# A change to a kernel

A Trainium2 kernel in raw Bass. Each change is traced through the code before it is run; then its result is given, and at the end why.

## The inputs

From the reference program:

~~~python
kernel_name = 'mk_sandwich_d1_jaxref_r4_44d4f3'
~~~

The reference program's inputs, by name, type and shape:

~~~text
L0_attn_hidden_states: float32 [2, 1024, 512]
L0_attn_Wq: float32 [512, 512]
L0_attn_bq: float32 [512]
L0_attn_Wk: float32 [512, 512]
L0_attn_bk: float32 [512]
L0_attn_Wv: float32 [512, 512]
L0_attn_bv: float32 [512]
L0_ffn_Wg: float32 [512, 8]
L0_ffn_W1: float32 [8, 512, 704]
L0_ffn_W3: float32 [8, 512, 704]
L0_ffn_W2: float32 [8, 704, 512]
L0_ffn_sw1: float32 [512, 704]
L0_ffn_sw3: float32 [512, 704]
L0_ffn_sw2: float32 [704, 512]
~~~

## The kernel

This version passes the check below. Parts that the changes do not touch are left out, as marked.

~~~python
from contextlib import ExitStack
import concourse.bass as bass
from concourse import mybir
ALU = mybir.AluOpType
ACT = mybir.ActivationFunctionType
AXX = mybir.AxisListType.X
F32 = mybir.dt.float32
F32R = mybir.dt.float32r
BF16 = mybir.dt.bfloat16
U32 = mybir.dt.uint32
P = 128
T = 2048
SEQ = 1024
D = 512
HEADS = 16
HD = 32
NB = 8
E = 8
H = 704
# ... lines 20 to 24 left out
FAR_ROW = 1048576.0
VW = 2 * HD + 4
OB = 64
# ... lines 28 to 39 left out
        self.busy = [list(first) for _ in bufs]
        self.slots = slots
    def take(self, at=None):
        if at is None:
            self.n += 1
        i = self.n % len(self.bufs) if at is None else at
        free, self.busy[i] = self.busy[i], []
        return i, self.bufs[i], free
class Queues:
# ... lines 49 to 52 left out
    def do(self, e, fn, after=(), mark=True):
        inc = None
        out = None
        if mark:
            self.count[e] += 1
            inc = (self.sem[e], 1)
            out = Mark(self.sem[e], self.count[e])
        self.q[e].append((tuple(after), fn, inc))
        return out
    def dma(self, e, slot, fn, after=()):
        m = slot.next()
        self.q[e].append((tuple(after), fn, (slot.sem, 16)))
        return m
    def emit(self, e, eng):
        reached = {}
        for after, fn, inc in self.q[e]:
            need = {}
            for m in after:
                if m is not None and m.count > need.get(id(m.sem), (0, None))[0]:
# ... lines 72 to 79 left out
def sandwich(nc, x, wq, bq, wk, bk, wv, bv, wg, w1, w3, w2, s1, s3, s2, out):
# ... lines 81 to 85 left out
    qtok = nc.dram_tensor("scr_qtok", (T, D), F32, kind="Internal").ap()
    ctxd = nc.dram_tensor("scr_ctx", (T, D), F32, kind="Internal").ap()
    x1d = nc.dram_tensor("scr_x1", (T, D), F32, kind="Internal").ap()
# ... lines 89 to 92 left out
    qrows = qtok.rearrange("t (h d) -> (t h) d", d=HD)
    crows = ctxd.rearrange("t (h d) -> (t h) d", d=HD)
    with ExitStack() as top:
        sems = {e: top.enter_context(nc.semaphore(f"s_{e}")) for e in ("pe", "dve", "act", "pool")}
        Q = Queues(sems)
        do, dma = Q.do, Q.dma
# ... lines 99 to 101 left out
        def sb(stack, name, shape, dt=F32):
            return stack.enter_context(nc.sbuf_tensor(name, shape, dt))
        banks = [top.enter_context(nc.psum_tensor(f"bank{i}", [P, 512], F32)) for i in range(4)]
        wide = top.enter_context(nc.psum_tensor("wide", [P, 1024], F32))
        wide2 = top.enter_context(nc.psum_tensor("wide2", [P, 1024], F32))
        banks += [wide2[:, 0:512], wide2[:, 512:1024]]
        def f(ap):
            return ap.bitcast(F32)
        def copy(e, dst, src, after):
            if e == "act":
                return do(e, lambda g: g.activation(dst, src, ACT.Copy), after)
            return do(e, lambda g: g.tensor_copy(dst, src), after)
        def tt(dst, a, b, op, after, e="dve"):
            return do(e, lambda g: g.tensor_tensor(dst, a, b, op), after)
        def ts(dst, a, s1_, s2_, op0, op1, after, e="dve"):
            if op1 is None:
                return do(e, lambda g: g.tensor_scalar(dst, a, s1_, None, op0), after)
            return do(e, lambda g: g.tensor_scalar(dst, a, s1_, s2_, op0, op1), after)
# ... lines 120 to 123 left out
        def mm(ps, a, b, start, stop, after=(), mark=False):
            return do("pe", lambda g: g.matmul(ps, a, b, start=start, stop=stop, skip_group_check=True),
                      after, mark=mark)
        def tr(ps, a, idn, after=(), mark=False):
            return do("pe", lambda g: g.transpose(ps, a, idn), after, mark=mark)
        def split(hi, lo, src, e_hi, after):
            a = copy(e_hi, hi, src, after)
            b = tt(lo, src, f(hi), ALU.subtract, list(after) + [a])
            return [a, b]
        ident = sb(top, "ident", [P, P])
# ... lines 134 to 140 left out
        FG = sb(top, "FG", [P, 16], U32)
        GK = sb(top, "GK", [P, 16])
        GC = sb(top, "GC", [P, 16, HD])
# ... lines 144 to 148 left out
        STC = Ring([sb(top, f"STC{i}", [P, 16]) for i in range(4)])
        early = ExitStack()
        tri = sb(early, "tri", [P, P])
        sel = sb(early, "sel", [P, 4, 16])
        bqk = sb(early, "bqk", [P, 2, 4])
        bvb = sb(early, "bvb", [P, D])
        IG = sb(early, "IG", [P, 2, 8], U32)
# ... lines 156 to 161 stand in the diff
        MR = Ring([sb(early, f"MR{i}", [NB, P], F32R) for i in range(4)])
        W_ = Ring([wide, wide2])
        k0 = do("pool", lambda g: g.memset(ident[:, :], 0.0))
        m_id = do("pool", lambda g: g.affine_select(out=ident[:, :], in_=ident[:, :], compare_op=ALU.not_equal,
# ... lines 166 to 171 stand in the diff
        m_tri = do("pool", lambda g: g.tensor_copy(trib[:, :], tri[:, :]), [k0])
        m_ones = do("pool", lambda g: g.memset(onesb[:, :], 1.0))
        k0 = do("pool", lambda g: g.memset(sel[:, :, :], 1.0))
        k0 = do("pool", lambda g: g.affine_select(out=sel[:, :, :], in_=sel[:, :, :], compare_op=ALU.is_ge, fill=0.0,
                                                  base=0, pattern=[[128, 4], [-32, 16]], channel_multiplier=1), [k0])
        m_sel = do("pool", lambda g: g.affine_select(out=sel[:, :, :], in_=sel[:, :, :], compare_op=ALU.is_ge,
                                                     fill=0.0, base=31, pattern=[[-128, 4], [32, 16]],
                                                     channel_multiplier=-1), [k0])
        for i in range(E):
            do("pool", lambda g, i=i: g.memset(wt8[:, i:i + 1], float(E - i)))
            m_e = do("pool", lambda g, i=i: g.memset(e256[:, i:i + 1], float(CAP * i)))
        m_cst = m_e
        NRM = [sb(early, f"NRM{b}", [16, SEQ]) for b in range(2)]
# ... lines 185 to 193 stand in the diff
        for b in KS0:
            k0 = do("pool", lambda g, b=b: g.memset(f(b[96:97, :]), -1.0), [k0])
            m_krow.append(k0)
        m_vzero = []
        for b in VS0:
            do("pool", lambda g, b=b: g.memset(b[64:128, 0, :], 0.0), [k0])
            k0 = do("pool", lambda g, b=b: g.memset(b[0:64, 8, :], 0.0), [k0])
            m_vzero.append(k0)
# ... lines 202 to 207 stand in the diff
        m_bias = Mark(cs.sem, 64)
        m_wg = []
        def load_bias():
            dma("sp", cs, lambda g: g.dma_start(bqk[:, 0, :], bq.rearrange("(c p) -> p c", p=P),
                                                allow_slow_non_contiguous=True))
            dma("sp", cs, lambda g: g.dma_start(bqk[:, 1, :], bk.rearrange("(c p) -> p c", p=P),
                                                allow_slow_non_contiguous=True))
            dma("sp", cs, lambda g: g.dma_start(bvb[:, :], bv.partition_broadcast(P)))
            dma("sp", cs, lambda g: g.dma_start(wgs[:, :, :], wg.rearrange("(k p) e -> p k e", p=P)))
        def norm_scale(src, st, after):
            a = do("dve", lambda g: g.bn_stats(st[:, 8:14], src), after)
            a = do("dve", lambda g: g.bn_aggr(st[:, 0:2], st[:, 8:14]), [a])
            a = ts(st[:, 3:4], st[:, 1:2], EPS, None, ALU.add, None, [a])
            return do("pool", lambda g: g.tensor_tensor(st[:, 2:3], st[:, 3:4], mhalf[:, :], ALU.pow), [a, m_half])
        def product3(ps, lh, ll, rh, rl, start, stop, after=(), mark=False):
            mm(ps, lh, rh, start, False, after)
            mm(ps, lh, rl, False, False)
            return mm(ps, ll, rh, False, stop, mark=mark)
# ... lines 226 to 231 left out
        def load_13(j, g):
            v1, v3 = [a.rearrange("(k p) n -> p k n", p=P) for a in jobs[j][0:2]]
            after, busy13[g] = busy13[g], []
            c0, c1 = 256 * g, min(256 * g + 256, H)
            dma("sp", s13[g], lambda e: e.dma_start(rb[:, :, c0:c1], v1[:, :, c0:c1]), after)
            if g == 2:
                dma("sp", s13[g], lambda e: e.dma_start(rb[:, :, H:H + 64], v3[:, :, 640:H]), after)
            c3 = min(c1, 640)
            m13[j, g] = dma("sp", s13[g], lambda e: e.dma_start(rb[:, :, H + 64 + c0:H + 64 + c3], v3[:, :, c0:c3]),
                            after)
        def load_2(j, g):
            a2_ = jobs[j][2]
            after, busy2[g] = busy2[g], []
            if g < 2:
                m2[j, g] = dma("sp", sr2[g], lambda e: e.dma_start(
                    r2[:, 2 * g:2 * g + 2, :], a2_[256 * g:256 * g + 256, :].rearrange("(m p) n -> p m n", p=P)), after)
                return
            dma("sp", sr2[g], lambda e: e.dma_start(r2[:, 4, :], a2_[512:640, :]), after)
            for r in (slice(0, 64), slice(64, P)):
                m2[j, g] = dma("sp", sr2[g], lambda e, r=r: e.dma_start(r2[r, 5, :], a2_[640:H, :]), after)
        QS = Ring(QS0, [slot() for _ in QS0])
        KS = Ring(KS0, [slot() for _ in KS0])
        VS = Ring(VS0, [slot() for _ in VS0])
# ... lines 255 to 267 stand in the diff
            toks = slice(b * SEQ, (b + 1) * SEQ)
            rows = slice(h * HD, (h + 1) * HD)
            qi, qb, qfree = QS.take()
            ki, kb, kfree = KS.take()
            for part, l in enumerate((0, 1, 1)):
                mq = dma("sp", QS.slots[qi], lambda g, part=part, l=l: g.dma_start(
                    f(qb[32 * part:32 * part + 32, :]), qd[l, rows, toks]), qfree + list(after))
            for part, l in enumerate((0, 1, 0)):
                mk = dma("sp", KS.slots[ki], lambda g, part=part, l=l: g.dma_start(
                    f(kb[32 * part:32 * part + 32, :]), kd[l, rows, toks]), kfree + list(after))
            heads[n] = dict(qi=qi, q=qb, ki=ki, k=kb, mq=mq, mk=mk)
        def load_v(m, after=()):
            b, q4 = divmod(m, 4)
            vi, vb, vfree = VS.take()
            t0 = b * SEQ
            fr = vfree + list(after)
            cols = slice(q4 * 2 * VW, (q4 + 1) * 2 * VW)
            s = VS.slots[vi]
            dma("sp", s, lambda g: g.dma_start(vb[0:64, 0, :], vd[t0:t0 + 64, cols]), fr)
            dma("sp", s, lambda g: g.dma_start(
                vb[:, 1:8, :], vd[t0 + 64:t0 + 960, cols].rearrange("(j p) c -> p j c", p=P)), fr)
            mv = dma("sp", s, lambda g: g.dma_start(vb[64:128, 8, :], vd[t0 + 960:t0 + SEQ, cols]), fr)
            vq[m] = dict(i=vi, v=vb, m=mv)
        row_slots = [slot() for _ in range(6)]
        def row_max(n, u, at=None):
            hd = heads[n]
            wi, wb, wfree = W_.take(at)
            if u == 0:
                hd["mi"], hd["mx"], hd["mfree"] = MX.take()
                hd["mfree"].append(m_mxz)
            mx, mfree = hd["mx"], hd["mfree"]
            for a in range(4):
                i = 4 * u + a
                lo, hi = max(0, 128 * i - 64), min(SEQ, 128 * i + 192)
                c0 = a * 256 + (64 if i == 0 else 0)
                m_s = mm(wb[:, c0:c0 + hi - lo], hd["q"][0:96, i * P:(i + 1) * P], hd["k"][0:96, lo:hi],
                         True, True, [hd["mq"], hd["mk"]] + wfree, mark=(a == 3))
            if u == 0:
                a1 = red(mx[:, 0:1], wb[:, 64:256], ALU.max, [m_s] + mfree)
                a2 = red(mx[:, 1:4], wb[:, 256:1024].rearrange("p (a c) -> p a c", a=3), ALU.max, [m_s])
            else:
                a1 = red(mx[:, 4:7], wb[:, 0:768].rearrange("p (a c) -> p a c", a=3), ALU.max, [m_s])
                a2 = red(mx[:, 7:8], wb[:, 768:960], ALU.max, [m_s])
            W_.busy[wi].append(a2)
            hd["m_mx"] = a2
        def row_shift(n, ring, at=None):
            hd = heads[n]
            ti, tb, tfree = ring.take(at)
            m_t = tr(tb[0:72, 0:P], hd["mx"][:, :], ident[:, :], [hd["m_mx"], m_id] + tfree, mark=True)
            MX.busy[hd["mi"]].append(m_t)
            ri, rw, rfree = MR.take()
            m_c = copy("act", rw[:, :], tb[0:NB, 0:P], [m_t] + rfree)
            ring.busy[ti].append(m_c)
            qb = hd["q"]
            hd["m_row"] = dma("sp", row_slots[hd["qi"]], lambda g: g.dma_start(
                f(qb[96:97, :]).rearrange("o (b q) -> o b q", q=P), f(rw[:, :])), [m_c])
            MR.busy[ri].append(hd["m_row"])
        with ExitStack() as st:
            vtr = Ring([sb(st, f"vt{i}", [P, HEADS // 2, VW]) for i in range(2)], [slot(), slot()])
            hl = Ring([sb(st, f"hl{i}", [P, 2, 512], F32R) for i in range(4)], [slot() for _ in range(4)])
            qtr = Ring([sb(st, f"qt{i}", [P, 512]) for i in range(2)], [slot(), slot()])
# ... lines 329 to 392 left out
            def ln_turn(t):
# ... lines 394 to 399 left out
                ti, tb, tfree = tp.take()
                for k in range(4):
                    m_t = tr(tb[:, k * P:(k + 1) * P], d["h"][:, k * P:(k + 1) * P], ident[:, :],
# ... lines 403 to 414 left out
            def proj_group(g4):
# ... lines 416 to 419 left out
                late = []
# ... lines 421 to 431 left out
                def rows_of_q(j):
                    def run():
                        ti, tb, tfree = qtp.take()
                        for c in range(4):
                            m_t = tr(tb[:, c * P:(c + 1) * P], qs[c][1][:, j * P:(j + 1) * P], ident[:, :],
                                     tfree + [qs[c][2]], mark=(c == 3))
                        bi, bb, bfree = qtr.take()
                        m_c = copy("act", bb[:, :], tb[:, :], [m_t] + bfree)
                        qtp.busy[ti].append(m_c)
                        r0 = tok + j * P
                        m_s = dma("sp", qtr.slots[bi], lambda g: g.dma_start(qtok[r0:r0 + P, :], bb[:, :]), [m_c])
# ... lines 443 to 448 left out
                for n in range(2):
                    for c in range(4):
# ... lines 451 to 465 left out
                        m_s = dma("sp", hl.slots[li], lambda g, dst=dst, lb=lb: g.dma_start(
# ... lines 467 to 496 left out
                for j in range(4):
                    pi, pb, pfree = pj.take()
                    for k in range(4):
                        m_p = product3(pb[:, :], HTb[:, 0, k, j * P:(j + 1) * P], HTb[:, 1, k, j * P:(j + 1) * P],
                                       WHL[2][0][:, k, :], WHL[2][1][:, k, :], k == 0, k == 3,
                                       pfree + ready + m_w[2, 3], mark=(k == 3))
                    while late:
                        late.pop(0)()
                    vi, vb, vfree = vtr.take()
                    m_v = tt(vb[:, :, 1:2 * HD + 1], pb[:, :].rearrange("p (h d) -> p h d", d=2 * HD),
                             bvb[:, :].rearrange("p (h d) -> p h d", d=2 * HD), ALU.add, [m_p, m_bias] + vfree)
# ... lines 508 to 510 left out
                    m_s = dma("sp", vtr.slots[vi], lambda g, dst=dst, vb=vb: g.dma_start(
                        dst, vb[:, :, :].rearrange("p h d -> p (h d)")), [m_v, m_vone])
                    vtr.busy[vi].append(m_s)
                    vstore.append(m_s)
                    if g4 == 3:
                        if j == 3:
                            fence_ps.extend([m_p, m_v, Q_last(Q, "act")])
                        first_maxima(j, m_keys)
                HT.busy[hti].append(m_p)
            def first_maxima(at, m_keys):
                if at == -2:
                    W_.busy[1] = tp.busy[0] + tp.busy[1]
                if at < 0:
                    row_max(0, at + 2, 1)
                if at == 0:
                    row_shift(0, W_, 1)
# ... lines 527 to 531 left out
                    for i in (2, 3):
                        m_krow.append(do("pool", lambda g, b=KS.bufs[i]: g.memset(f(b[96:97, :]), -1.0),
                                         [m_keys, Q_last(Q, "pool")]))
                    load_head(2, kv_b0)
                if at == 1:
                    W_.busy[0] = qtp.busy[0] + m_nrm[-1:]
                    row_max(1, 0, 1)
                if at == 2:
                    row_max(1, 1, 0)
                    load_head(3, kv_b0)
                if at == 3:
                    row_shift(1, W_, 1)
            tk = [{} for _ in range(2)]
            def topk_part(b, r, part):
                N_, V_, I_ = NRM[b], TV[b], TI[b]
                prev = [tk[b]["m"]] if r + part else list(m_nrm[2 * b:2 * b + 2])
                v8 = V_[:, 8 * r:8 * r + 8]
                i8 = I_[:, 8 * r:8 * r + 8]
                if part == 0:
                    m = do("dve", lambda g: g.max(v8, N_[:, :]), prev)
                elif part == 1:
# ... lines 553 to 555 left out
                tk[b]["m"] = m
            def topk_round(b, r):
                for part in range(3 if r < 7 else 2):
                    topk_part(b, r, part)
            def topk_step(u):
                if u % 2 == 0 and 18 <= u < 34:
                    topk_round(0, (u - 18) // 2)
                if u == 34:
                    topk_ids(0)
# ... lines 565 to 574 stand in the diff
                a2 = ts(E_[:, 1, :], F_[:, :], float(SEQ - 1), FAR_ROW, ALU.is_equal, ALU.mult, [a])
                a3 = do("dve", lambda g: g.memset(E_[:, :, 62:64], 0.0), [a1, a2])
                for r in range(2):
                    af = ts(D_[:, r, :], F_[:, :], float(HEADS), RC[:, b:b + 1], ALU.mult, ALU.add, [a, m_rc])
                s_ = tt(S_f[:, 0, :], D_[:, 0, :], E_[:, 0, :], ALU.add, [a3, af])
                s_ = tt(S_f[:, 0, :], S_f[:, 0, :], E_[:, 1, :], ALU.add, [s_])
                s_ = copy("dve", S_f[:, 1, :], S_f[:, 0, :], [s_])
                tk[b]["ids"] = (af, s_)
            def topk_rows(b, tb, tfree):
                D_, S_f = FD[b], FS[b]
                af, s_ = tk[b]["ids"]
                tr(tb[:, 0:16], D_[:, :, :].rearrange("p a b -> p (a b)"), ident[0:16, 0:16], [af] + tfree)
                m_t = tr(tb[:, 16:32], S_f[:, :, :].rearrange("p a b -> p (a b)"), ident[0:16, 0:16], [s_], mark=True)
                for o, dst in ((0, IG), (16, ISC)):
                    v = tb[:, o:o + 16].rearrange("p (g s) -> p g s", s=2)
                    for s in range(2):
                        m = copy("dve", dst[64 * s:64 * s + 64, b, :], v[64 * s:64 * s + 64, :, s], [m_t])
                m_ig[b] = m
                return m
            qt_b0, kv_b0, fence_ps = [], [], []
# ... lines 595 to 598 left out
            for g4 in range(4):
                proj_group(g4)
                if g4 == 1:
                    qt_b0 += qtstore
                    kv_b0 += qkstore + vstore
            m_zero = stores[0]
            fence = fence_ps + [m_ig[0], m_zero]
# ... lines 606 to 612 left out
        def load_tile(t):
            ci, cb, cf = CX.take()
            xi, xb, xf_ = XX.take()
            mc = dma("sp", CX.slots[ci], lambda g: g.dma_start(cb[:, :], ctxd[t * P:(t + 1) * P, :]),
                     cf + ctx_ready[t // 8])
            mx_ = dma("sp", XX.slots[xi], lambda g: g.dma_start(xb[:, :], xf[t * P:(t + 1) * P, :]), xf_)
            loads[t] = (ci, cb, mc, xi, xb, mx_)
        hs = {}
        def h_mean(t):
# ... lines 622 to 625 left out
            hs[t] = dict(si=si, sb=sb_, m_r=norm_scale(cb[:, :], sb_, [mc] + sf))
        def h_x1(t):
# ... lines 628 to 630 left out
            m_n = ts(cb[:, :], cb[:, :], sb_[:, 0:1], sb_[:, 2:3], ALU.subtract, ALU.mult, [d["m_r"]])
            m_x1 = tt(xb[:, :], xb[:, :], cb[:, :], ALU.add, [m_n, mx_], e="pool")
            CX.busy[ci].append(m_x1)
            m_s = dma("sp", x1_slots[t % 4], lambda g: g.dma_start(x1d[t * P:(t + 1) * P, :], xb[:, :]),
                      [m_x1] + ([x1_marks[t - 4]] if t >= 4 else []))
            x1_marks.append(m_s)
            XX.busy[xi].append(m_s)
            d["m_x1"] = m_x1
        def h_mean2(t):
            d = hs[t]
            d["m_r"] = norm_scale(loads[t][4][:, :], d["sb"], [d["m_x1"]])
        with ExitStack() as st:
            def ring(name, n, shape, dt=F32, slots=False, first=fence_ps):
                return Ring([sb(st, f"{name}{i}", shape, dt) for i in range(n)],
                            [slot() for _ in range(n)] if slots else None, first=first)
            for r, shape, n, dt in ((QS, [97, SEQ], 6, F32R), (KS, [97, SEQ], 6, F32R), (VS, [P, 9, 2 * VW], 2, F32)):
                for i in range(len(r.bufs), n):
                    r.bufs.append(sb(st, f"late{next(names)}", shape, dt))
                    r.busy.append(list(fence))
                    r.slots.append(slot())
            CT = ring("CT", 2, [P, NB, P], slots=True, first=fence)
            PT = ring("PT", 6, [P, 512])
            PTG = ring("PTG", 3, [P, 512])
            RS = ring("RS", 2, [P, NB])
# ... lines 655 to 662 stand in the diff
            m_krows = {i: m for i, m in enumerate(m_krow)}
            def late_rows():
                k0 = Q_last(Q, "pool")
                for i in range(len(m_krow), len(KS.bufs)):
                    k0 = do("pool", lambda g, b=KS.bufs[i]: g.memset(f(b[96:97, :]), -1.0), begun + [k0])
                    m_krows[i] = k0
                for b in VS.bufs[len(m_vzero):]:
# ... lines 670 to 695 stand in the diff
                     ((3, 256, 0, 256), (7, 768, 256, 512)),
                     ((0, 0, 0, 128), (8, 896, 384, 512), (4, 384, 128, 384)))
            def local_scores(n, u):
                hd = heads[n]
                si, sbk, sfree = ST_.take()
                q, k = hd["q"], hd["k"]
                after = [hd["mq"], hd["mk"], hd["m_row"], m_krows[hd["ki"]]] + sfree
                for t, q0, c0, c1 in UNITS[u]:
                    k0 = min(max(0, 128 * t - 64), SEQ - P)
                    m_s = mm(sbk[:, c0:c1], k[0:97, k0:k0 + P], q[0:97, q0:q0 + c1 - c0], True, True, after,
                             mark=(t, q0, c0, c1) == UNITS[u][-1])
                if u == 3:
                    QS.busy[hd["qi"]].append(m_s)
                    KS.busy[hd["ki"]].append(m_s)
                pi, pt, pfree = PT.take()
                m_e = act(pt[:, :], sbk[:, :], ACT.Exp, [m_s] + pfree, scale=SCALE)
                ST_.busy[si].append(m_e)
                hd["pt", u] = (pi, pt, m_e)
            def local_values(n, u):
                hd = heads[n]
                V = vq[n // 4]
                v0 = (n % 4) // 2 * VW + (HD + 1) * (n % 2)
                pi, pt, m_e = hd["pt", u]
                if u == 0:
                    hd["oi"], hd["o"], hd["ofree"] = O_.take()
                ob = hd["o"]
                after = [m_e, V["m"], m_vzero[V["i"]]] + hd["ofree"]
                parts = [(t, q0, c0, c1) for t, q0, c0, c1 in UNITS[u] if t != 4]
                if u == 3:
                    parts += [(4, 384, 128, 256), (4, 512, 256, 384)]
                for n_, (t, q0, c0, c1) in enumerate(parts):
                    row, col = OB * (q0 // 512), q0 % 512
                    m_o = mm(ob[row:row + HD + 1, col:col + c1 - c0], V["v"][:, t, v0:v0 + HD + 1], pt[:, c0:c1],
                             u == 0, u == 3, after, mark=(n_ == len(parts) - 1))
                PT.busy[pi].append(m_o)
                if u == 3:
                    si, os, sfree = OS.take()
                    m_c = copy("act", os[0:OB + HD + 1, :], ob[0:OB + HD + 1, :], [m_o] + sfree)
                    hd["out"] = (si, os, m_c)
            def local_turn(n):
                hd = heads[n]
                si, os, m_c = hd["out"]
                for a in range(4):
                    m_t = tr(hd["o"][:, a * P:a * P + OB + HD + 1], os[0:OB + HD + 1, a * P:(a + 1) * P],
                             ident[0:OB + HD + 1, 0:OB + HD + 1], [m_c, m_id], mark=(a == 3))
                OS.busy[si].append(m_t)
                hd["m_t"] = m_t
            def local_finish(n):
                hd = heads[n]
                m, j = divmod(n, 4)
                ob = hd["o"][:, :].rearrange("p (a g c) -> p g a c", g=2, c=OB)
                c_s, c_v = (0, 1) if n % 2 == 0 else (HD, 0)
# ... lines 748 to 752 left out
                m_r = do("dve", lambda g: g.reciprocal(r4, ob[:, :, :, c_s]), [hd["m_t"]] + rfree)
                m_f = tt(cb[:, :, j * HD:(j + 1) * HD].rearrange("p (g a) d -> p g a d", g=2), ob[:, :, :, c_v:c_v + HD],
                         r4.unsqueeze(3).broadcast_to([P, 2, 4, HD]), ALU.mult, [m_r] + cfree)
                RS.busy[ri].append(m_f)
                O_.busy[hd["oi"]].append(m_f)
                if j == 3:
                    b, q4 = divmod(m, 4)
                    mk = dma("sp", CT.slots[ci], lambda g: g.dma_start(
                        ctxd[b * SEQ:(b + 1) * SEQ, q4 * P:(q4 + 1) * P].rearrange("(a p) c -> p a c", p=P),
                        cb[:, :, :]), [m_f])
                    CT.busy[ci].append(mk)
                    ctx_stored[m] = [mk]
            def global_scores(i):
                wi, wb, wfree = W_.take()
                pgi, pg, pgfree = PG.take()
                sgi, sg, sgfree = SG.take()
                g_ = gp[i] = dict(pgi=pgi, pg=pg, sgi=sgi, sg=sg)
# ... lines 770 to 780 stand in the diff
                sg = g_["sg"]
                m_x = red(sg[:, 0:1], g_["w"][:, :], ALU.max, [g_["m_s"]] + g_["sgfree"])
                g_["m_b"] = ts(sg[:, 1:2], sg[:, 0:1], -SCALE, None, ALU.mult, None, [m_x])
            def global_exp(i):
                g_ = gp[i]
                g_["m_e"] = act(g_["pg"][:, :], g_["w"][:, :], ACT.Exp, [g_["m_b"]] + g_["pgfree"],
                                bias=g_["sg"][:, 1:2], scale=SCALE, accum_out=g_["sg"][:, 3:4])
                W_.busy[g_["wi"]].append(g_["m_e"])
            TILES = ([0, 1, 2, 3], [4, 5, 6, 7], [8])
            def global_turn(i, r):
                g_ = gp[i]
                ti, tb, tfree = ST_.take()
                pi, pt, pfree = PTG.take()
                n = len(TILES[r])
                for k, t in enumerate(TILES[r]):
                    k0 = 0 if t == 0 else SEQ - P if t == 8 else 128 * t - 64
                    m_t = tr(tb[:, k * P:(k + 1) * P], g_["pg"][:, k0:k0 + P], ident[:, :],
                             [g_["m_e"]] + tfree, mark=(k == n - 1))
                if r == 2:
                    PG.busy[g_["pgi"]].append(m_t)
                m_c = copy("act", pt[:, 0:n * P], tb[:, 0:n * P], [m_t] + pfree)
                ST_.busy[ti].append(m_c)
                g_["pt", r] = (pi, pt, m_c)
            def global_values(i):
                g_ = gp[i]
                V = vq[i // 2]
                v0 = (i % 2) * VW + 1
                g_["wi"], w, wfree = W_.take()
                for r in range(3):
                    pi, pt, m_c = g_["pt", r]
                    for k, t in enumerate(TILES[r]):
                        row = 64 * (t % 2)
                        m_o = mm(w[row:row + 64, 0:P], V["v"][:, t, v0:v0 + 2 * HD], pt[:, k * P:(k + 1) * P], t < 2, t > 6,
                                 [m_c, V["m"], m_vzero[V["i"]]] + wfree, mark=(k == len(TILES[r]) - 1))
                    PTG.busy[pi].append(m_o)
                if i % 2 == 1:
# ... lines 817 to 843 stand in the diff
            def scatter_rows(m):
                for i in (2 * m, 2 * m + 1):
                    b, g = divmod(i, 8)
                    sc.append(dma("pool", sc_slots[i % 2], lambda e, b=b, g=g, i=i: e.indirect_dma_start(
                        out=crows, out_offset=bass.IndirectOffsetOnAxis(ap=ISC[:, b, g:g + 1], axis=0),
                        in_=GC[:, i, :], in_offset=None,
                        bounds_check=T * HEADS - 1, oob_is_err=False),
                        ctx_stored[m] + [gp[i]["m_f"], m_ig[b]] + ([sc[i - 2]] if i >= 2 else [])))
                if m % 4 == 3:
                    ctx_ready[m // 4] = sc[-2:]
# ... lines 854 to 872 stand in the diff
                        load_head(2 * i + 5)
                    if k == 2 and i % 2 == 0 and i < 14:
                        load_v(i // 2 + 1)
                    if k == 7 and 2 <= i < 8:
                        (load_13 if i < 5 else load_2)(0, (i - 2) % 3)
# ... lines 878 to 896 stand in the diff
                if g >= 4 and g % 4 == 0:
                    for u in range(4):
                        local_values(g // 4 - 1, u)
# ... lines 900 to 907 stand in the diff
                    scatter_rows(i // 2 - 1)
                if g == 76:
                    load_tile(0)
                    load_tile(1)
                if g >= 78 and g % 4 == 0 and (g - 80) // 4 < 12:
                    t, what = divmod((g - 80) // 4, 3)
                    (h_mean, h_x1, h_mean2)[what](t)
                if g in chores:
                    chores[g]()
# ... lines 917 to 919 left out
            fence = [gp[15]["m_f"], Q_last(Q, "pe"), Q_last(Q, "act"), Q_last(Q, "dve"), Q_last(Q, "pool")]
            fence_ct = ctx_stored[7]
        early.close()
        with ExitStack() as st:
            XT = Ring([sb(st, f"XT{i}", [P, 2, 4, 512], F32R) for i in range(2)])
            XL = Ring([sb(st, f"XL{i}", [P, 4, P]) for i in range(2)])
            H2 = sb(st, "H2", [P, 7, D])
            CUM = sb(st, "CUM", [P, 17, E])
            W13H = sb(st, "W13H", [P, 4, 2 * H], F32R)
            W13L = sb(st, "W13L", [P, 4, 2 * H], F32R)
            W2H = sb(st, "W2H", [P, 6, D], F32R)
            W2L = sb(st, "W2L", [P, 6, D], F32R)
            HH = sb(st, "HH", [P, 2, 6, 512], F32R)
            h2s = [slot() for _ in range(2)]
            SIL = Ring([sb(st, f"SIL{i}", [P, 512]) for i in range(2)], first=fence_ct)
            OUTR = Ring([sb(st, f"OUTR{i}", [P, D]) for i in range(2)], [slot() for _ in range(2)],
                        first=fence_ct)
            LG = sb(st, "LG", [P, 10, 4, E])
            LS = sb(st, "LS", [P, 12, 4])
            XP = sb(st, "XP", [P, 16, E])
            XS = sb(st, "XS", [P, 2, 16])
            CUMB = sb(st, "CUMB", [P, 4, E], BF16)
            OHB = sb(st, "OHB", [P, 4, E], BF16)
            FSI = sb(st, "FSI", [P, 16], U32)
            UP = Ring(banks[0:4])
            DN = Ring([wide[:, 0:512], wide[:, 512:1024]])
            TPC = Ring([banks[4]])
            MSC = Ring([banks[5]])
            begun = fence
# ... lines 949 to 952 left out
            def split_13(j, c, e_hi):
                s = slice(c * P, (c + 1) * P)
                g = (c if c < 6 else c - 6) // 2
                w13[c] = split(W13H[:, :, s], W13L[:, :, s], rb[:, :, s], e_hi, [m13[j, g]] + free13[c] + begun)
                busy13[g] += w13[c]
            def split_2(j, m, e_hi):
                w2m[m] = split(W2H[:, m, :], W2L[:, m, :], r2[:, m, :], e_hi, [m2[j, m // 2]] + free2[m] + begun + fence_ct)
                busy2[m // 2] += w2m[m]
            hfree = [[] for _ in range(6)]
            def up(XTb, x0, xready, N, step):
                ready = []
                for m in range(6):
# ... lines 965 to 972 left out
                    for ps, c, fr in tiles:
                        s = slice(c * P, (c + 1) * P)
                        for k in range(4):
                            m_p = product3(ps[:, 0:N], W13H[:, k, s], W13L[:, k, s], XTb[:, 0, k, x0:x0 + N],
                                           XTb[:, 1, k, x0:x0 + N], k == 0, k == 3, fr + w13[c] + xready,
                                           mark=(k == 3))
# ... lines 979 to 984 left out
                    m_s = act(sl[r, 0:N], a_in, ACT.Silu, [m_p] + sf)
# ... lines 986 to 1014 left out
                def take(t, di, ps, m_p):
                    oi, ob, of = OUTR.take()
                    m_o = copy("act", ob[:, :], ps, [m_p] + of)
                    DN.busy[di].append(m_o)
                    dst = dst_of(t)
                    m_st = dma("sp", OUTR.slots[oi], lambda g: g.dma_start(dst, ob[:, :]), [m_o])
                    OUTR.busy[oi].append(m_st)
                    marks.append(m_st)
# ... lines 1023 to 1027 left out
            def turned(src, dst, col, after, free, ring=None):
                ring = ring or TPC
                ti, tb, tf = ring.take()
                for k in range(4):
                    m_t = tr(tb[:, k * P:(k + 1) * P], src[:, k * P:(k + 1) * P], ident[:, :],
# ... lines 1033 to 1058 left out
            def h_turn(t):
# ... lines 1060 to 1070 left out
                else:
                    d["li"], d["dst"], fr = XL.take()
                    ti, tb, tf = TPC.take()
                    for k in range(4):
                        m_t = tr(tb[:, k * P:(k + 1) * P], H2[:, t % 7, k * P:(k + 1) * P], ident[:, :],
# ... lines 1076 to 1159 left out
            def prepare(q, n):
# ... lines 1161 to 1168 left out
                if 0 <= n - 2 < rows:
                    xi, xb, m_ = d_["rows"][n - 2]
                    m_t, s = turned(xb, d_["b"], (n - 2) * P, [m_], d_["free"])
# ... lines 1172 to 1184 left out
            def fetch(t, shared):
# ... lines 1186 to 1188 left out
                mg = dma("pool", ga_slots[i], lambda e: e.indirect_dma_start(
                    out=gb, out_offset=None, in_=oed,
                    in_offset=bass.IndirectOffsetOnAxis(ap=FG[:, t:t + 1], axis=0)),
# ... lines 1192 to 1211 left out
            def conclude(t):
                gb, mg, ci, cb, mc, xi, xb, mx_, si, sb_, m_r = comb[t]
                m_n = ts(cb[:, :], cb[:, :], sb_[:, 0:1], sb_[:, 2:3], ALU.subtract, ALU.mult, [m_r])
                STC.busy[si].append(m_n)
                m_f = tt(xb[:, :], xb[:, :], cb[:, :], ALU.add, [m_n, mx_])
# ... lines 1217 to 1248 left out
            for q, (job, g) in enumerate(passes):
                d_ = xt[q]
                N = 256 if 1 <= job <= 8 else 512
# ... lines 1252 to 1300 left out
                    def take(t, di, ps, m_p):
                        k_(t, di, ps, m_p)
                        if q == 0:
                            work()
# ... lines 1305 to 1311 left out
                    def take(t, di, ps, m_p):
                        combine(4 * g + t, ps, [m_p], lambda a: DN.busy[di].append(a))
                        if t % 2 == 1:
                            conclude(4 * g + t - 1)
                            conclude(4 * g + t)
                        if t < 2:
                            fetch(4 * g + t + 2, False)
# ... lines 1319 to 1338 left out
def Q_last(Q, e):
    return Mark(Q.sem[e], Q.count[e])
# ... lines 1341 to 1361 left out
~~~

## The check

Each version is built for the chip and then run in the instruction-level simulator with its race detector on. The run must end, and the outputs must be finite and agree with the reference within bounds. A version can fail by a data race, a semaphore race, a deadlock, NaN or inf, wrong values, a read of memory that it has not written, or a refusal by the build. The simulator fills memory that was never written with NaN and refuses most reads of bytes that still belong to an earlier tile.

## Change 1, to the kernel above

~~~diff
--- before.py
+++ after.py
@@ -156,6 +156,9 @@
         G = sb(early, "G", [P, 16, HD])
         QS0 = [sb(early, f"QSe{i}", [97, SEQ], F32R) for i in range(2)]
         KS0 = [sb(early, f"KSe{i}", [97, SEQ], F32R) for i in range(2)]
+        GS = [sb(early, f"GS{i}", [P, 96], F32R) for i in range(2)]
+        GT = [sb(early, f"GT{i}", [96, 192], F32R) for i in range(2)]
+        twice = sb(early, "twice", [P, 64])
         VS0 = [sb(early, "VSe", [P, 9, 2 * VW])]
         WQK = [[sb(early, f"W{a}{h}", [P, 4, D], F32R) for h in "HL"] for a in "QK"]
         MX = Ring([sb(early, f"MX{i}", [P, 72]) for i in range(4)])
@@ -166,6 +169,7 @@
                                                     fill=1.0, base=0, pattern=[[-1, P]], channel_multiplier=1), [k0])
         k0 = do("pool", lambda g: g.memset(mhalf[:, :], -0.5))
         m_half = k0
+        m_two = do("dve", lambda g: g.tensor_tensor(twice[:, :], ident[:, 0:64], ident[:, 64:128], ALU.add), [m_id])
         k0 = do("pool", lambda g: g.memset(tri[:, :], 1.0))
         k0 = do("pool", lambda g: g.affine_select(out=tri[:, :], in_=tri[:, :], compare_op=ALU.is_ge,
                                                   fill=0.0, base=0, pattern=[[1, P]], channel_multiplier=-1), [k0])
@@ -185,9 +189,9 @@
         TV = [sb(early, f"TV{b}", [16, 64]) for b in range(2)]
         TI = [sb(early, f"TI{b}", [16, 64], U32) for b in range(2)]
         IDF = [sb(early, f"IDF{b}", [16, 64]) for b in range(2)]
-        FD = [sb(early, f"FD{b}", [16, 2, 64]) for b in range(2)]
-        FS = [sb(early, f"FS{b}", [16, 2, 64]) for b in range(2)]
-        EQ = [sb(early, f"EQ{b}", [16, 2, 64]) for b in range(2)]
+        FD = [sb(early, "FD", [16, 2, 64])] * 2
+        FS = [sb(early, "FS", [16, 2, 64])] * 2
+        EQ = [sb(early, "EQ", [16, 2, 64])] * 2
         RC = sb(early, "RC", [16, 2])
         zs = slot()
         m_krow, k0 = [], m_cst
@@ -202,6 +206,8 @@
         m_kfirst = k0
         for b in MX.bufs:
             m_mxz = do("pool", lambda g, b=b: g.memset(b[:, :], 0.0), [m_kfirst])
+        for b in GT:
+            m_zgt = do("pool", lambda g, b=b: g.memset(f(b[:, 64:128]), 0.0))
         m_rc = do("pool", lambda g: g.iota(RC[:, :], [[SEQ * HEADS, 2]], base=0, channel_multiplier=1,
                                            allow_small_or_imprecise_dtypes=True), [m_kfirst])
         cs = slot()
@@ -255,13 +261,27 @@
         m_ig = {}
         gs_slots = [slot() for _ in range(4)]
         gm, m_gt = [], {}
-        def gather_q(b, after):
-            for g in range(8):
-                i = 8 * b + g
-                gm.append(dma("pool", gs_slots[i % 4], lambda e, g=g, i=i: e.indirect_dma_start(
-                    out=G[:, i, :], out_offset=None, in_=qrows[0:(b + 1) * SEQ * HEADS, :],
-                    in_offset=bass.IndirectOffsetOnAxis(ap=IG[:, b, g:g + 1], axis=0)),
-                    list(after) + [m_ig[b]] + ([gm[i - 4]] if i >= 4 else [])))
+        def gather(i, after=()):
+            b, g = divmod(i, 8)
+            gm.append(dma("pool", gs_slots[i % 4], lambda e: e.indirect_dma_start(
+                out=G[:, i, :], out_offset=None, in_=qrows[0:(b + 1) * SEQ * HEADS, :],
+                in_offset=bass.IndirectOffsetOnAxis(ap=IG[:, b, g:g + 1], axis=0)),
+                list(after) + [m_ig[b]] + ([gm[i - 4]] if i >= 4 else [])))
+        stacked = {}
+        gs_busy, gt_busy = [[], []], [[], []]
+        def stack_split(i):
+            gs = GS[i % 2]
+            a1 = copy("pool", gs[:, 32:96].rearrange("p (l d) -> p l d", l=2),
+                      G[:, i, :].unsqueeze(1).broadcast_to([P, 2, HD]),
+                      [gm[i], Q_last(Q, "pool")] + gs_busy[i % 2])
+            stacked[i] = tt(gs[:, 0:32], G[:, i, :], f(gs[:, 32:64]), ALU.subtract, [a1], e="pool")
+        def stack_q(i, ring):
+            ti, tb, tfree = ring.take()
+            m_t = tr(tb[0:96, 0:P], f(GS[i % 2][:, :]), ident[:, :], [stacked[i], m_id] + tfree, mark=True)
+            gs_busy[i % 2] = [m_t]
+            m_gt[i] = copy("act", GT[i % 2][:, :].rearrange("p (z t) -> p z t", z=3)[:, 0:3:2, :],
+                           tb[0:96, 0:P].rearrange("p (z t) -> p z t", z=2), [m_t] + gt_busy[i % 2])
+            ring.busy[ti].append(m_gt[i])
         heads, vq = {}, {}
         def load_head(n, after=()):
             b, h = divmod(n, HEADS)
@@ -565,10 +585,13 @@
                 if u == 35:
                     ti, tb, tfree = tp.take()
                     tp.busy[ti].append(topk_rows(0, tb, tfree))
-                    gather_q(0, qt_b0)
+                if 36 <= u < 44:
+                    gather(u - 36, qt_b0)
+                if u in (45, 46):
+                    stack_split(u - 45)
             def topk_ids(b):
                 F_, D_, S_f, E_ = IDF[b], FD[b], FS[b], EQ[b]
-                a = copy("dve", F_[:, :], TI[b][:, :], [tk[b]["m"]])
+                a = copy("dve", F_[:, :], TI[b][:, :], [tk[b]["m"], m_ig.get(0)])
                 a = do("dve", lambda g: g.memset(F_[:, 62:63], 0.0), [a])
                 a = do("dve", lambda g: g.memset(F_[:, 63:64], float(SEQ - 1)), [a])
                 a1 = ts(E_[:, 0, :], F_[:, :], 0.0, FAR_ROW, ALU.is_equal, ALU.mult, [a])
@@ -655,8 +678,6 @@
             OS = ring("OS", 2, [P, 512])
             PG = ring("PG", 1, [P, SEQ])
             SG = ring("SG", 2, [P, 4])
-            GS = sb(st, "GS", [P, 8, 96], F32R)
-            GT = sb(st, "GT", [96, 16, 192], F32R)
             ST_ = Ring(banks[0:3], first=fence_ps)
             O_ = Ring(banks[3:4], first=fence_ps)
             begun = fence
@@ -670,26 +691,6 @@
                     do("pool", lambda g, b=b: g.memset(b[64:128, 0, :], 0.0), [k0])
                     k0 = do("pool", lambda g, b=b: g.memset(b[0:64, 8, :], 0.0), [k0])
                     m_vzero.append(k0)
-            stacked = {}
-            def stack_split(b):
-                r = slice(8 * b, 8 * b + 8)
-                a1 = copy("pool", GS[:, :, 32:64], G[:, r, :], gm[8 * b + 4:8 * b + 8] + fence_ps + gs_busy + [Q_last(Q, "pool")])
-                a2 = copy("pool", GS[:, :, 64:96], G[:, r, :], [a1])
-                a3 = tt(GS[:, :, 0:32], G[:, r, :], f(GS[:, :, 32:64]), ALU.subtract, [a2], e="pool")
-                if b == 0:
-                    m_zgt.append(do("pool", lambda g: g.memset(f(GT[:, :, 64:128]), 0.0), fence_ps + [a3]))
-                stacked[b] = [a2, a3]
-            def stack_q(b):
-                r = slice(8 * b, 8 * b + 8)
-                wi, wb, wfree = W_.take()
-                for k in range(8):
-                    m_t = tr(wb[0:96, k * P:(k + 1) * P], f(GS[:, k, :]), ident[:, :],
-                             stacked[b] + wfree, mark=(k == 7))
-                gs_busy[:] = [m_t]
-                m_gt[b] = copy("act", GT[:, r, :].rearrange("p r (z t) -> p r z t", z=3)[:, :, 0:3:2, :],
-                               wb[0:96, :].rearrange("p (r z t) -> p r z t", r=8, z=2), [m_t] + fence_ps)
-                W_.busy[wi].append(m_gt[b])
-            gs_busy, m_zgt = [], []
             ct, ctx_stored, gp = {}, {}, {}
             UNITS = (((1, 0, 0, 256), (5, 512, 256, 512)),
                      ((2, 128, 0, 256), (6, 640, 256, 512)),
@@ -770,11 +771,12 @@
                 for c in range(2):
                     for s in range(2):
                         hd = heads[2 * i + s]
-                        m_s = mm(wb[:, c * 512:(c + 1) * 512], GT[:, i, 64 * s:64 * s + 128],
+                        m_s = mm(wb[:, c * 512:(c + 1) * 512], GT[i % 2][:, 64 * s:64 * s + 128],
                                  hd["k"][0:96, c * 512:(c + 1) * 512], s == 0, s == 1,
-                                 [hd["mk"], m_gt[i // 8]] + m_zgt + wfree, mark=(c == 1))
+                                 [hd["mk"], m_gt[i], m_zgt] + wfree, mark=(c == 1))
                         if c == 1:
                             KS.busy[hd["ki"]].append(m_s)
+                gt_busy[i % 2] = [m_s]
                 g_.update(wi=wi, w=wb, m_s=m_s, pgfree=pgfree, sgfree=sgfree)
             def global_max(i):
                 g_ = gp[i]
@@ -817,27 +819,26 @@
                     VS.busy[V["i"]].append(m_o)
                 si, os, sfree = OS.take()
                 m_c = copy("act", os[:, 0:P], w[:, 0:P], [m_o] + sfree)
+                W_.busy[g_["wi"]].append(m_c)
                 g_["os"] = (si, os, m_c)
-                g_["back"] = w[:, 512:512 + P]
             def global_back(i):
                 g_ = gp[i]
                 si, os, m_c = g_["os"]
-                g_["m_t"] = tr(g_["back"], os[:, 0:P], ident[:, :], [m_c, m_id], mark=True)
+                ti, tb, tfree = ST_.take()
+                g_["back"] = (ti, tb)
+                g_["m_t"] = mm(tb[:, 0:64], os[:, 0:P], twice[:, :], True, True, [m_c, m_two] + tfree, mark=True)
                 OS.busy[si].append(g_["m_t"])
             def global_finish(i):
                 g_ = gp[i]
                 sg = g_["sg"]
-                w = g_["back"]
+                ti, tb = g_["back"]
                 m_r = do("dve", lambda g: g.reciprocal(sg[:, 2:3], sg[:, 3:4]), [g_["m_e"]])
-                halves = []
                 for s in range(2):
                     rw = slice(64 * s, 64 * s + 64)
-                    c0 = HD * s
-                    m_c = copy("dve", GC[rw, i, :], w[rw, c0:c0 + HD], [g_["m_t"]])
-                    halves.append(tt(GC[rw, i, :], GC[rw, i, :], w[rw, 64 + c0:64 + c0 + HD], ALU.add, [m_c]))
-                m_f = ts(GC[:, i, :], GC[:, i, :], sg[:, 2:3], None, ALU.mult, None, [m_r] + halves)
+                    m_f = ts(GC[rw, i, :], tb[rw, HD * s:HD * s + HD], sg[rw, 2:3], None, ALU.mult, None,
+                             [m_r, g_["m_t"]])
                 SG.busy[g_["sgi"]].append(m_f)
-                W_.busy[g_["wi"]].append(halves[1])
+                ST_.busy[ti].append(m_f)
                 g_["m_f"] = m_f
             sc_slots = [slot() for _ in range(2)]
             sc = []
@@ -854,19 +855,15 @@
             def rows_1():
                 ti, tb, tfree = ST_.take()
                 ST_.busy[ti].append(topk_rows(1, tb, tfree))
-                gather_q(1, begun)
-            chores = {1: late_rows, 48: lambda: topk_ids(1), 50: rows_1, 56: lambda: stack_split(1),
-                      63: lambda: stack_q(1)}
+            chores = {1: late_rows, 48: lambda: topk_ids(1), 50: rows_1}
             parts = [(r, part) for r in range(8) for part in range(3) if r < 7 or part < 2]
-            for at, (r, part) in zip([g for g in range(48) if g % 8 in (2, 5, 6, 7)], parts):
+            for at, (r, part) in zip([g for g in range(48) if g % 8 in (0, 5, 6, 7)], parts):
                 chores[at] = lambda r=r, part=part: topk_part(1, r, part)
-            stack_split(0)
             for b in busy13 + busy2:
                 b += begun
-            ROW_MAX = {0: (0, 0), 3: (0, 1), 4: (1, 0), 5: (1, 1)}
+            ROW_MAX = {0: (0, 0), 3: (0, 1), 4: (1, 0), 6: (1, 1)}
             def slot_of(g):
                 i, k = divmod(g, 8)
-                late = 1 if i == 0 else 0
                 if i < 16:
                     if k == 0 and i < 14:
                         load_head(2 * i + 4)
@@ -878,19 +875,25 @@
                     local_scores(g // 4, k % 4)
                     if k in ROW_MAX and k != 4 and i < 15:
                         row_max(2 * i + 2 + ROW_MAX[k][0], ROW_MAX[k][1])
-                    if g == 1:
-                        stack_q(0)
-                    if k == 1 + late:
+                    if g == 0:
+                        stack_q(0, ST_)
+                    if k == 6 and i < 15:
+                        stack_q(i + 1, ST_)
+                    if k == 4 and 6 <= i < 14:
+                        gather(i + 2)
+                    if k == 1 and 1 <= i < 15:
+                        stack_split(i + 1)
+                    if k == 1:
                         global_scores(i)
-                if k == 7 and i < 15:
-                    row_shift(2 * i + 3, ST_)
+                if k == 0 and 0 < i < 16:
+                    row_shift(2 * i + 1, ST_)
                 if g >= 5 and g % 4 == 1:
                     local_turn((g - 5) // 4)
                     local_finish((g - 5) // 4)
                 if k == 1 and i > 0:
                     global_back(i - 1)
                     global_finish(i - 1)
-                if k == 1 + late and i < 16:
+                if k == 1 and i < 16:
                     global_max(i)
                 if k == 3 and i < 16:
                     global_exp(i)
@@ -900,8 +903,8 @@
                 if k == 4 and i < 15:
                     row_shift(2 * i + 2, ST_)
                     row_max(2 * i + 2 + ROW_MAX[k][0], ROW_MAX[k][1])
-                if i < 16 and 4 <= k - late < 7:
-                    global_turn(i, k - 4 - late)
+                if i < 16 and 4 <= k < 7:
+                    global_turn(i, k - 4)
                 if k == 0 and i > 0:
                     global_values(i - 1)
                 if k == 4 and i % 2 == 0 and 0 < i < 16:
~~~

### Trace

1. The hunks, in order.
 - `early` gains GS (2 × [P,96]), GT (2 × [96,192]) and `twice` [P,64].
 - DVE builds `twice` from ident.
 - FD, FS and EQ become one buffer each for both batches.
 - Pool zeroes GT columns 64:128.
 - `gather`, `stack_split` and `stack_q` work per index i.
 - topk_step spreads the gathers over u=36..43 and the splits over 45, 46; `topk_ids` waits on `m_ig.get(0)`.
 - The late GS/GT and the block versions go.
 - global_scores reads `GT[i % 2]`.
 - global_values releases its wide tile after the ACT copy; global_back is a matmul into an ST_ bank; global_finish is two tensor_scalars.
 - chores, ROW_MAX, row_shift and the `late` offsets move.

2. Space. `early` gains 768 + 1536 + 256 = 2560 B and loses 3 × 512 = 1536 B, so +1024 B. The late stage loses 3072 + 12288 B. The projection stage's total cannot be formed from the printed lines, and its growth is 1 KiB.

3. Does `twice` sum the right rows? `ident[:,0:64] + ident[:,64:128]` is 1 at row d and at row d+64. With lhsT = os[:,0:128], out[q,d] = os[d,q] + os[64+d,q]. The old code took the full transpose and added columns c0 and 64+c0 for each half, which is the same sum. Both operands are F32, the output is 64 columns of one bank, and start and stop are both True. Its readers wait for m_two, which waits for m_id. Closed.

4. Shared FD/FS/EQ. For b=0, `m_ig.get(0)` is None, and emit tests `m is not None`. For b=1 (g=48), the first copy waits on m_ig[0], a DVE copy that itself waited on the PE mark after both transposes. The TensorE page has matmuls complete in order, so FD's reader is done too. All later writes chain from `a`. EQ is read only on DVE, before `s_`. No overwrite gets ahead of its reader.

5. GS contents. The copy writes hi into 32:64 and 64:96 through a broadcast source [P,2,32], and the subtract writes lo into 0:32 after a1. That is the old layout. Pool touches SBUF only. Waiting on the subtract alone covers the copy, because the subtract waited on it. The Q_last wait also covers pool-to-pool order, which the Trainium skill's GPSIMD page requires across cores.

6. GS reuse. stack_split(0) and stack_split(1) run at u=45, 46. stack_q(0) at g=0 sets gs_busy[0]; stack_split(2) at g=9 reads it. stack_q(1) at g=6; stack_split(3) at g=17. Middle: stack_q(7) at g=54, stack_split(9) at g=65. Last: stack_split(15) at g=113, after stack_q(13) at g=102. Every split follows the turn it needs.

7. GT reuse. stack_q(i+1) at k=6 of slot i overwrites the buffer read by global_scores(i-1), whose final marked matmul was put in gt_busy at k=1 of slot i-1. stack_q(2) at g=14 waits on global_scores(0) from g=1. The copy hits columns 0:64 and 128:192; the middle is zero, and m_zgt is waited on by PE. Score operands 0:128 and 64:192 are [q0,0] and [0,q1], as before. m_gt[0] is set at g=0, before global_scores(0) at g=1.

8. Gathers. gather(8) comes at g=52, after rows_1 at 50 sets m_ig[1]; gather(15) at slot 13, k=4, before stack_split(15) at slot 14. Is the lost `begun` wait a race on qtok? late_rows at g=1 puts pool memsets with `begun + [k0]` on the same in-order pool queue (four krow entries against six KS buffers), so every later pool gather is issued after those waits. The dependency survives through that queue. gather 0..7 keep qt_b0.

9. Gather semaphores. gather(4) waits gm[0] before adding to slot 0, so stack_split(0)'s wait for 16 is already satisfied on pool by that earlier wait. gather(12), slot 10, waits gm[8], and stack_split(8) was issued in slot 7. No ambiguous count.

10. Does topk_step reach u=46? Its caller is left out. If it stopped earlier, `stacked[1]` would be missing; the two 4-deep loops printed (8 + 4 steps over four groups) are compatible with 48 steps. It stays an unseen line.

11. Wide ring W_, two buffers: can one be taken before its user records a release? Slot order is row_max k=0 (released at once), global_values k=0 (released by m_c), global_scores k=1 (held to k=3), row_max k=3, then global_exp, row_max k=4, row_max k=6. Only one take lies between scores and exp, and it gets the other buffer; at k=4 the scores buffer already carries m_e. Slot 0 has no values take and the same k=1..4 order. Slot 15 has no row_max. stack_q(0) taking W_ is gone since it uses ST_.

12. ST_ ring, three banks: local_scores, row_shift, stack_q, global_turn and rows_1 each append their release within the call. global_back takes a bank and global_finish, the next line, appends m_f. No take intervenes. The first tensor_scalar half precedes m_f in DVE's strict FIFO, so m_f covers it. The scatter waits on m_f.

13. The other rings. OS: the local and global takes at k=0 are both released at k=1. SG: scores(i) takes the slot opposite to i-1 before finish(i-1). PG: taken at k=1, released at k=6. PTG: three taken at k=4..6, released by global_values. MX: at most two live of four.

14. Row shifts. Head 2i+3 gets maxima at k=4 and k=6 and its shift at k=0 of the next slot; local_scores for it begins at k=4 there. Slot 0: head 3's maxima at 4 and 6, shift at g=8, scores at g=12. Last: head 31's shift at g=120, scores at 124. Head 1 was shifted in first_maxima. m_row always exists. A late shift also cannot hit the reused q buffer, since its max matmuls waited for that load.

15. Top-k parts of batch 1: 23 parts over g%8 in (0,5,6,7), 24 places below 48, the last at g=46. topk_ids(1) at 48. Keys 1, 48 and 50 do not collide.

16. global_finish operands: tb[64:128], GC[64:128] and sg[64:128] start on the same partition, with one PSUM input. Every wait names an operation traced earlier, so no cycle arises. The riskiest access is the batch-1 gather without `begun`, closed by late_rows' pool waits; what remains open is the last value of u and 1 KiB of space. The forecast is that it passes.

Verdict before the run: it passes the check (chance of passing: 84 in 100).

### Result

The version passed the check. It also gave the right result on a Trainium2 chip.

## Why change 1 passed

A near version failed with a data race:

~~~text
RaceCondition: Serialization hazard (Pool instruction with Q7 core 0 writing SBUF partitions 96-111 then Pool instruction with Q7 core 6 writing SBUF partitions 96-111): the earlier instruction is Pool instruction #73 and engine Pool is only synchronized with Pool instructions through #72 when the current instruction issues; two Q7 cores both reading, or both writing, the same 16 SBUF partitions at the same time can corrupt data and hang the Pool engine (seen on trn2 hardware). Make the Pool engine wait for the earlier instruction's completion before it issues the current one.
Earlier instruction:
[cut]
~~~

From that version to this one:

~~~diff
--- before.py
+++ after.py
@@ -273,5 +273,6 @@
             gs = GS[i % 2]
             a1 = copy("pool", gs[:, 32:96].rearrange("p (l d) -> p l d", l=2),
-                      G[:, i, :].unsqueeze(1).broadcast_to([P, 2, HD]), [gm[i]] + gs_busy[i % 2])
+                      G[:, i, :].unsqueeze(1).broadcast_to([P, 2, HD]),
+                      [gm[i], Q_last(Q, "pool")] + gs_busy[i % 2])
             stacked[i] = tt(gs[:, 0:32], G[:, i, :], f(gs[:, 32:64]), ALU.subtract, [a1], e="pool")
         def stack_q(i, ring):
~~~

The easiest place to break is the first copy in `stack_split`. It starts at partition 0 and covers 128 partitions, so core 6 writes 96-111. An earlier Pool instruction starting at partition 96 has core 0 on that same group. The KS row memsets `g.memset(f(b[96:97, :]), -1.0)` have that shape. Pool #73 is likely one of them; the message as printed, cut after `Earlier instruction:`, shows neither instruction's source line.

The buffers need not overlap. The rule comes from the message: two Q7 cores both reading or both writing the same 16 partitions is a hazard, so Pool must wait for the earlier instruction. The GPSIMD page supplies the ground, that consecutive Pool instructions are no barrier between cores.

The near version waited only on `[gm[i]] + gs_busy[i % 2]`: a DMA mark and, from i=2 on, a PE mark. Nothing there covers Pool's latest compute instruction, and the checker saw Pool synchronized only through #72. `Q_last(Q, "pool")`, the only wait added, names the latest count when the copy is queued. The subtract then waits on `a1`.

The kernel before the change carried the same `[Q_last(Q, "pool")]` in its block `stack_split`.

The trace in hindsight. The forecast was right. Step 5 decided it: it credits Q_last with Pool-to-Pool order across cores. It does not name a preceding instruction that starts at partition 96, nor that the cores count from the operand's start, so the wait is closed in general terms. Step 16 ranks the batch-1 gather as riskiest, while the near version failed at the copy. Step 10 rested on left-out lines for u reaching 46, and step 2 left the projection stage's total unformed. The pass settles both: the build found space and `stacked[1]` existed.

To carry over. When a Pool instruction is moved or split, check whether the Pool instruction before it starts at another partition, so that different Q7 cores serve the same 16 partitions, and find the wait on its completion even where the two share no buffer.
